# A change to a kernel

A Trainium2 kernel in Tile for eight cores. Each change is traced through the code before it is run; then its result is given, and at the end why.

## The inputs

From the reference program:

~~~python
kernel_name = 'mk_adaln_d1_jaxref_r4_37875c'
~~~

The reference program's inputs, by name, type and shape, before any split over the cores:

~~~text
L0_attn_x: bfloat16 [8, 1024, 256]
L0_attn_norm_w: bfloat16 [256]
L0_attn_in_proj_w: bfloat16 [1024, 256]
L0_attn_conv_w: bfloat16 [512, 4]
L0_attn_conv_b: bfloat16 [512]
L0_attn_x_proj_w: bfloat16 [48, 512]
L0_attn_dt_proj_w: bfloat16 [512, 16]
L0_attn_dt_proj_b: bfloat16 [512]
L0_attn_A_log: bfloat16 [512, 16]
L0_attn_D: bfloat16 [512]
L0_attn_out_proj_w: bfloat16 [256, 512]
L0_ffn_gate_w: bfloat16 [16, 256]
L0_ffn_ws_in: bfloat16 [256, 256]
L0_ffn_vs_in: bfloat16 [256, 256]
L0_ffn_ws_out: bfloat16 [256, 256]
L0_ffn_e_win: bfloat16 [16, 256, 128]
L0_ffn_e_vin: bfloat16 [16, 256, 128]
L0_ffn_e_wout: bfloat16 [16, 128, 256]
L0_c: bfloat16 [8, 256]
L0_wmod: bfloat16 [256, 1536]
~~~

## The kernel

This version passes the check below. Lines that stand in the diff are not repeated here, as marked.

~~~python
# ... lines 1 to 4 stand in the diff
F32R = mybir.dt.float32r
AL = mybir.AluOpType
# ... lines 7 to 16 stand in the diff
def kernel(tc, ins, outs):
    nc = tc.nc
# ... lines 19 to 51 stand in the diff
        G.dma_start(out=vecs[:, 0:2], in_=I["attn_norm_w"].rearrange("(k p) -> p k", p=128))
        G.dma_start(out=vecs[:, 2:6], in_=I["attn_conv_b"].rearrange("(k p) -> p k", p=128))
        G.dma_start(out=vecs[:, 6:10], in_=I["attn_dt_proj_b"].rearrange("(k p) -> p k", p=128))
        G.dma_start(out=vecs[:, 10:14], in_=I["attn_D"].rearrange("(k p) -> p k", p=128))
        xpw = C([48, 512], BF, "xpw")
        SY.dma_start(out=xpw[:], in_=I["attn_x_proj_w"])
        dpw = C([128, 4, 16], BF, "dpw")
# ... lines 59 to 64 stand in the diff
        SY.dma_start(out=gw[:], in_=I["ffn_gate_w"])
# ... lines 66 to 112 stand in the diff
                for k in range(2):
# ... lines 114 to 131 stand in the diff
            g_ = C([128, 256], F32, nm)
            V.tensor_scalar(sg[:], mod[:, m, :], 0.0, 2.0, AL.is_ge, AL.mult)
            V.tensor_scalar(sg[:], sg[:], -1.0, None, AL.add)
            V.tensor_tensor(g_[:], mod[:, m, :], sg[:], AL.mult)
# ... lines 136 to 169 stand in the diff
            P.transpose(pt[:, k * 16:(k + 1) * 16], gw[:, k * 128:(k + 1) * 128], idb[0:16, 0:16])
        V.tensor_copy(gT[:], pt[:, 0:32].rearrange("p (k m) -> p k m", k=2))
        ow = C([128, 4, 256], F32R, "ow")
        for k in range(4):
            pt = mm(BF, 512)
            for i in range(2):
                P.transpose(pt[:, i * 128:(i + 1) * 128], opw[:, i, k * 128:(k + 1) * 128], idb[:])
            V.tensor_tensor(ow[:, k, :], pt[:, 0:256], ga[:], AL.mult)
        Dd = C([128, 4, 128], F16, "Dd")
        for k in range(4):
# ... lines 180 to 398 stand in the diff
~~~

## The check

Each version is built for the chip and then run in the instruction-level simulator with its race detector on. The run must end, and the outputs must be finite and agree with the reference within bounds. A version can fail by a data race, a semaphore race, a deadlock, NaN or inf, wrong values, a read of memory that it has not written, or a refusal by the build. The simulator fills memory that was never written with NaN and refuses most reads of bytes that still belong to an earlier tile. Tile gives a tile its slot at its first write; tiles of one tag take their slots in the order in which the code first writes them, while other ready work may be reordered; a deadlock over slots is found when the kernel is built.

## Change 1, to the kernel above

~~~diff
--- before.py
+++ after.py
@@ -1,4 +1,5 @@
-from concourse import mybir, bass
+from contextlib import ExitStack
+from concourse import bass, mybir
 BF = mybir.dt.bfloat16
 F32 = mybir.dt.float32
 F16 = mybir.dt.float16
@@ -7,10 +8,12 @@
 AF = mybir.ActivationFunctionType
 ET = mybir.EngineType
 T = 1024
-CHUNKS = [512, 512]
-TMAX = max(CHUNKS)
+CHUNKS = [256, 256, 256, 256]
 NT = T // 128
+FT = 256
 EPS = 1e-5
+BIG = 3e38
+SET_EXP = "natural_log_exp_and_others"
 def input_shard_spec():
     ax = ("core_a", "core_b", "hbm")
     return {"L0_attn_x": (ax, None, None), "L0_c": (ax, None)}
@@ -19,33 +22,34 @@
     V, S_, G, P, SY = nc.vector, nc.scalar, nc.gpsimd, nc.tensor, nc.sync
     out = outs[0]
     I = {k[3:]: v[tuple(slice(None) for _ in v.shape)] for k, v in ins.items()}
-    from contextlib import ExitStack
     es = ExitStack()
     with es:
         const = es.enter_context(tc.tile_pool(name="const", bufs=1))
         wk = es.enter_context(tc.tile_pool(name="wk", bufs=2))
         dram = es.enter_context(tc.tile_pool(name="dram", bufs=1, space=bass.MemoryType.DRAM))
-        psb = es.enter_context(tc.psum_pool(name="psb", bufs=3))
+        psb = es.enter_context(tc.psum_pool(name="psb", bufs=2))
         psy = es.enter_context(tc.psum_pool(name="psy", bufs=1))
-        psm = es.enter_context(tc.psum_pool(name="psm", bufs=4))
+        psm = es.enter_context(tc.psum_pool(name="psm", bufs=3))
         pro_es = ExitStack()
         pro = pro_es.enter_context(tc.tile_pool(name="pro", bufs=1))
-        PRO = {"x_sb", "wmod", "win", "wsc", "h", "mod", "ca1", "gas", "gbs", "ga", "gb", "c3", "junk", "opw", "xpw", "dpw", "alog", "gw", "gbb"}
+        PRO = {"x_sb", "wmod", "win", "h", "mod", "ca1", "ga", "gb", "c3", "junk", "opw", "xpw", "dpw", "alog", "gw", "gbb"}
         def C(shape, dt, name):
             return (pro if name in PRO else const).tile(shape, dt, name=name)
-        late = []
-        def W(shape, dt, name, bufs=2):
-            return (late[0] if late else wk).tile(shape, dt, name=name, tag=name, bufs=bufs)
+        def W(shape, dt, name, bufs=2, pool=None):
+            return (pool or wk).tile(shape, dt, name=name, tag=name, bufs=bufs)
         def mm(dt=F32, cols=512):
             return psm.tile([128, cols], dt, name="mm", tag="mm")
+        c_sb = C([128, 2], BF, "c_sb")
+        SY.dma_start(out=c_sb[:], in_=I["c"][0].rearrange("(k p) -> p k", p=128))
         x_sb = C([128, NT, 256], BF, "x_sb")
-        SY.dma_start(out=x_sb[:], in_=I["attn_x"][0].rearrange("(i p) c -> p i c", p=128))
-        c_sb = C([128, 2], BF, "c_sb")
-        G.dma_start(out=c_sb[:], in_=I["c"][0].rearrange("(k p) -> p k", p=128))
+        xr = I["attn_x"][0].rearrange("(i p) c -> p i c", p=128)
+        SY.dma_start(out=x_sb[:, 0:2, :], in_=xr[:, 0:2, :])
         wmod = C([128, 2, 1536], BF, "wmod")
-        S_.dma_start(out=wmod[:], in_=I["wmod"].rearrange("(k p) n -> p k n", p=128))
+        wmr = I["wmod"].rearrange("(k p) n -> p k n", p=128)
+        SY.dma_start(out=wmod[:, :, 0:512], in_=wmr[:, :, 0:512])
         win = C([128, 8, 256], BF, "win")
-        SY.dma_start(out=win[:], in_=I["attn_in_proj_w"].rearrange("(i p) c -> p i c", p=128))
+        wir = I["attn_in_proj_w"].rearrange("(i p) c -> p i c", p=128)
+        SY.dma_start(out=win[:, 0:4, :], in_=wir[:, 0:4, :])
         cw = C([128, 4, 4], BF, "cw")
         SY.dma_start(out=cw[:], in_=I["attn_conv_w"].rearrange("(i p) k -> p i k", p=128))
         vecs = C([128, 14], BF, "vecs")
@@ -59,6 +63,9 @@
         SY.dma_start(out=dpw[:], in_=I["attn_dt_proj_w"].rearrange("(i p) r -> p i r", p=128))
         alog = C([128, 4, 16], BF, "alog")
         SY.dma_start(out=alog[:], in_=I["attn_A_log"].rearrange("(i p) r -> p i r", p=128))
+        SY.dma_start(out=x_sb[:, 2:8, :], in_=xr[:, 2:8, :])
+        SY.dma_start(out=win[:, 4:8, :], in_=wir[:, 4:8, :])
+        SY.dma_start(out=wmod[:, :, 512:1536], in_=wmr[:, :, 512:1536])
         opw = C([128, 2, 512], BF, "opw")
         SY.dma_start(out=opw[:], in_=I["attn_out_proj_w"].rearrange("(i p) d -> p i d", p=128))
         gw = C([16, 256], BF, "gw")
@@ -66,47 +73,38 @@
         fin = C([128, 18, 2, 128], BF, "fin")
         fvi = C([128, 18, 2, 128], BF, "fvi")
         fout = C([128, 18, 256], BF, "fout")
-        for k in range(2):
-            SY.dma_start(out=fin[:, 0:16, k, :], in_=I["ffn_e_win"][:, k * 128:(k + 1) * 128, :].rearrange("e p h -> p e h"))
-            SY.dma_start(out=fvi[:, 0:16, k, :], in_=I["ffn_e_vin"][:, k * 128:(k + 1) * 128, :].rearrange("e p h -> p e h"))
-            SY.dma_start(out=fin[:, 16:18, k, :], in_=I["ffn_ws_in"][k * 128:(k + 1) * 128, :].rearrange("p (e h) -> p e h", e=2))
-            SY.dma_start(out=fvi[:, 16:18, k, :], in_=I["ffn_vs_in"][k * 128:(k + 1) * 128, :].rearrange("p (e h) -> p e h", e=2))
         SY.dma_start(out=fout[:, 0:16, :], in_=I["ffn_e_wout"].rearrange("e h d -> h e d"))
         SY.dma_start(out=fout[:, 16:18, :], in_=I["ffn_ws_out"].rearrange("(e h) d -> h e d", e=2))
+        for k in range(2):
+            ks = slice(k * 128, (k + 1) * 128)
+            SY.dma_start(out=fin[:, 0:16, k, :], in_=I["ffn_e_win"][:, ks, :].rearrange("e p h -> p e h"))
+            SY.dma_start(out=fin[:, 16:18, k, :], in_=I["ffn_ws_in"][ks, :].rearrange("p (e h) -> p e h", e=2))
+            SY.dma_start(out=fvi[:, 0:16, k, :], in_=I["ffn_e_vin"][:, ks, :].rearrange("e p h -> p e h"))
+            SY.dma_start(out=fvi[:, 16:18, k, :], in_=I["ffn_vs_in"][ks, :].rearrange("p (e h) -> p e h", e=2))
         id32 = C([128, 128], F32, "id32")
         G.memset(id32[:], 0.0)
         G.affine_select(out=id32[:], in_=id32[:], compare_op=AL.not_equal, fill=1.0, base=0,
                         pattern=[[-1, 128]], channel_multiplier=1)
-        idr = C([128, 128], F32R, "idr")
-        V.tensor_copy(idr[:], id32[:])
         id16 = C([128, 128], F16, "id16")
         V.tensor_copy(id16[:], id32[:])
         idb = C([128, 128], BF, "idb")
         V.tensor_copy(idb[:], id32[:])
-        idx16 = C([128, 128, 16], F16, "idx16")
-        V.tensor_copy(idx16[:], id32[:].unsqueeze(2).to_broadcast([128, 128, 16]))
-        vec = C([128, 14], F32, "vec")
-        V.tensor_copy(vec[:], vecs[:])
         epst = C([128, 1], F32, "epst")
         V.memset(epst[:], EPS)
-        eng = tc.manual_schedule(engines={ET.Activation})
-        es.enter_context(eng)
+        act_es = ExitStack()
+        act_es.enter_context(tc.manual_schedule(engines={ET.Activation}))
         csil = C([128, 2], F32, "csil")
         S_.activation(csil[:], c_sb[:], AF.Silu)
-        A = C([128, 4, 16], F32, "A")
-        S_.activation(A[:], alog[:], AF.Exp)
-        V.tensor_scalar(A[:], A[:], -1.0, None, AL.mult)
         c3 = C([128, 2, 3, 128], BF, "c3")
-        ctmp = C([128, 2], F32, "ctmp")
-        rem = csil
+        ctmp = C([128, 2, 2], F32, "ctmp")
+        rem = csil[:]
         for j in range(3):
-            for k in range(2):
-                V.tensor_copy(c3[:, k, j, :], rem[:, k:k + 1].to_broadcast([128, 128]))
+            V.tensor_copy(c3[:, :, j, :], rem.unsqueeze(2).to_broadcast([128, 2, 128]))
             if j < 2:
-                V.tensor_tensor(ctmp[:] if j == 0 else ctmp[:], rem[:], c3[:, :, j, 0], AL.subtract)
-                rem = ctmp
+                V.tensor_tensor(ctmp[:, j, :], rem, c3[:, :, j, 0], AL.subtract)
+                rem = ctmp[:, j, :]
         mod = C([128, 6, 256], F32, "mod")
-        for n in range(3):
+        def mod_rows(n):
             pm = mm()
             i = 0
             for j in range(3):
@@ -114,18 +112,219 @@
                     P.matmul(pm[:], c3[:, k, j, :], wmod[:, k, n * 512:(n + 1) * 512], start=(i == 0), stop=(i == 5))
                     i += 1
             V.tensor_copy(mod[:, 2 * n:2 * n + 2, :], pm[:].rearrange("p (a b) -> p a b", a=2))
+        def rstd(dst, src, scale):
+            S_.activation(dst, src, AF.Ln, bias=epst[:, 0:1], scale=scale)
+            S_.activation(dst, dst, AF.Exp, scale=-0.5)
+        st = C([128, NT, 6], F32, "st")
+        mv = C([128, NT, 2], F32, "mv")
+        rs = C([128, NT], F32, "rs")
+        ss = C([128, NT], F32, "ss")
+        rr = C([128, NT], F32, "rr")
+        h = C([128, NT, 256], F32, "h")
+        junk = C([128, 256], BF, "junk")
+        ca1 = C([128, 256], F32, "ca1")
+        def ln1_stats(lo, hi):
+            for i in range(lo, hi):
+                V.bn_stats(st[:, i, :], x_sb[:, i, :])
+                V.bn_aggr(mv[:, i, :], st[:, i, :])
+            rstd(rs[:, lo:hi], mv[:, lo:hi, 1], 1.0)
+        def ln1_h(lo, hi, eng):
+            for i in range(lo, hi):
+                V.tensor_scalar(h[:, i, :], x_sb[:, i, :], mv[:, i, 0:1], rs[:, i:i + 1], AL.subtract, AL.mult)
+                eng.tensor_tensor(h[:, i, :], h[:, i, :], ca1[:], AL.mult)
+                eng.tensor_tensor(h[:, i, :], h[:, i, :], mod[:, 0, :], AL.add)
+        def ln1_rr(lo, hi):
+            for i in range(lo, hi):
+                S_.activation(junk[:], h[:, i, :], AF.Square, accum_out=ss[:, i:i + 1])
+            rstd(rr[:, lo:hi], ss[:, lo:hi], 1.0 / 256)
+        S_.preload_act_table_set(SET_EXP)
+        mod_rows(0)
+        ln1_stats(0, 2)
+        V.tensor_scalar(ca1[:], mod[:, 1, :], 1.0, None, AL.add)
+        ln1_h(0, 2, V)
+        ln1_rr(0, 2)
+        vec = C([128, 14], F32, "vec")
+        V.tensor_copy(vec[:], vecs[:])
+        cwf = C([128, 4, 4], F32, "cwf")
+        V.tensor_copy(cwf[:], cw[:])
+        wxi = C([128, 2, 4, 512], F16, "wxi")
+        wz = C([128, 2, 512], BF, "wz")
+        ev = 0
+        for k in range(4):
+            wsc = pro.tile([128, 4, 256], F16, name="wsc", tag="wsc", bufs=2)
+            for et in range(4):
+                V.tensor_scalar(wsc[:, et, :], win[:, et, :], cwf[:, et, k:k + 1], None, AL.mult)
+            for ck in range(2):
+                pt = mm(F16, 512)
+                for et in range(4):
+                    P.transpose(pt[:, et * 128:(et + 1) * 128], wsc[:, et, ck * 128:(ck + 1) * 128], id16[:])
+                (V.tensor_copy if ck else S_.copy)(wxi[:, ck, k, :], pt[:])
+        hT = C([128, 2, 3 + T], F16, "hT")
+        V.memset(hT[:, :, 0:3], 0.0)
+        def hT_tile(i):
+            hr = W([128, 256], F32, "hr")
+            V.tensor_scalar(hr[:], h[:, i, :], rr[:, i:i + 1], None, AL.mult)
+            pt = mm()
+            for ck in range(2):
+                P.transpose(pt[:, ck * 128:(ck + 1) * 128], hr[:, ck * 128:(ck + 1) * 128], id32[:])
+            S_.activation(hT[:, 0, 3 + i * 128:3 + (i + 1) * 128], pt[:, 0:128], AF.Copy, scale=vec[:, 0:1])
+            V.tensor_scalar(hT[:, 1, 3 + i * 128:3 + (i + 1) * 128], pt[:, 128:256], vec[:, 1:2], None, AL.mult)
+        A = C([128, 4, 16], F32, "A")
+        S_.activation(A[:], alog[:], AF.Exp)
+        V.tensor_scalar(A[:], A[:], -1.0, None, AL.mult)
+        idx16 = C([128, 128, 16], F16, "idx16")
+        V.tensor_copy(idx16[:], id16[:].unsqueeze(2).to_broadcast([128, 128, 16]))
+        xpT = C([128, 4, 48], BF, "xpT")
+        pt = mm(BF, 512)
+        for k in range(4):
+            P.transpose(pt[:, k * 128:k * 128 + 48], xpw[:, k * 128:(k + 1) * 128], idb[0:48, 0:48])
+        V.tensor_copy(xpT[:], pt[:].rearrange("p (k m) -> p k m", k=4)[:, :, 0:48])
+        dpT = C([16, 512], BF, "dpT")
+        pt = mm(BF, 512)
+        for k in range(4):
+            P.transpose(pt[0:16, k * 128:(k + 1) * 128], dpw[:, k, :], idb[:])
+        V.tensor_copy(dpT[:], pt[0:16, :])
+        for ck in range(2):
+            pt = mm(BF, 512)
+            for et in range(4):
+                P.transpose(pt[:, et * 128:(et + 1) * 128], win[:, 4 + et, ck * 128:(ck + 1) * 128], idb[:])
+            V.tensor_copy(wz[:, ck, :], pt[:])
+        carry = C([128, 4, 16], F32, "carry")
+        cdram = dram.tile([16, T], F16, name="cdram")
+        wdram = dram.tile([16, T], BF, name="wdram")
+        every = [dram.tile([8, FT, 256], BF, name="every%d" % j) for j in range(T // FT)]
+        class Ch:
+            pass
+        def pre(ci):
+            d = chs[ci]
+            t0, tcn = d.t0, d.tcn
+            n = tcn // 128
+            def CT(shape, dt, name):
+                return W(shape, dt, name, 2)
+            d.u = CT([128, 4, tcn], F16, "u")
+            d.sz = CT([128, 4, tcn], F16, "sz")
+            d.dg = CT([128, n, 128, 16], F16, "dg")
+            d.dl = CT([128, 4, tcn], F32, "dl")
+            d.duT = CT([128, n, 512], F16, "duT")
+            if ci == 0:
+                for i in range(n):
+                    hT_tile(i)
+            per = 512 // tcn
+            def conv_bank(ms):
+                pu = mm()
+                first = True
+                for j, m in enumerate(ms):
+                    for k in range(4):
+                        for ck in range(2):
+                            P.matmul(pu[:, j * tcn:(j + 1) * tcn], wxi[:, ck, k, m * 128:(m + 1) * 128], hT[:, ck, t0 + k:t0 + k + tcn],
+                                     start=first, stop=(m == ms[-1] and k == 3 and ck == 1))
+                            first = False
+                def act():
+                    for j, m in enumerate(ms):
+                        S_.activation(d.u[:, m, :], pu[:, j * tcn:(j + 1) * tcn], AF.Silu, bias=vec[:, 2 + m:3 + m])
+                return act
+            def z_bank(ms):
+                pz = mm()
+                first = True
+                for j, m in enumerate(ms):
+                    for ck in range(2):
+                        P.matmul(pz[:, j * tcn:(j + 1) * tcn], wz[:, ck, m * 128:(m + 1) * 128], hT[:, ck, 3 + t0:3 + t0 + tcn],
+                                 start=first, stop=(m == ms[-1] and ck == 1))
+                        first = False
+                def act():
+                    S_.activation(d.sz[:, ms[0]:ms[-1] + 1, :], pz[:].rearrange("p (m t) -> p m t", t=tcn), AF.Silu)
+                return act
+            groups = [list(range(m, m + per)) for m in range(0, 4, per)]
+            jobs = [(conv_bank, g) for g in groups] + [(z_bank, g) for g in groups]
+            acts = []
+            for ji, (f, g) in enumerate(jobs):
+                acts.append(f(g))
+                yield
+                if len(acts) == 3 or ji == len(jobs) - 1:
+                    for a in acts:
+                        a()
+                    acts = []
+                    if ji < len(jobs) - 1 and ci > 0:
+                        S_.preload_act_table_set(SET_EXP)
+                    yield
+            S_.preload_act_table_set(SET_EXP)
+            px = mm()
+            for k in range(4):
+                P.matmul(px[0:48, 0:tcn], xpT[:, k, :], d.u[:, k, :], start=(k == 0), stop=(k == 3))
+            dtT = W([16, FT], F16, "dtT", 1)
+            S_.copy(dtT[:, 0:tcn], px[0:16, 0:tcn])
+            Ct = W([48, FT], F16, "Ct", 1)
+            S_.copy(Ct[32:48, 0:tcn], px[32:48, 0:tcn])
+            SY.dma_start(out=cdram[:, t0:t0 + tcn], in_=Ct[32:48, 0:tcn])
+            yield
+            pb = mm()
+            for i in range(n):
+                for k in range(4):
+                    P.matmul(pb[:, i * 16:(i + 1) * 16], d.u[:, k, i * 128:(i + 1) * 128], xpT[:, k, 16:32], start=(i == 0 and k == 0), stop=(i == n - 1 and k == 3))
+            Bt = W([128, 4, 16], F16, "Bt")
+            V.tensor_copy(Bt[:, 0:n, :], pb[:, 0:n * 16].rearrange("p (i s) -> p i s", s=16))
+            yield
+            df = W([128, 4], F32, "df")
+            for mp in range(0, 4, 2):
+                pds = []
+                for m in (mp, mp + 1):
+                    pd = mm()
+                    P.matmul(pd[:, 0:tcn], dpT[:, m * 128:(m + 1) * 128], dtT[:, 0:tcn], start=True, stop=True)
+                    e_ = W([128, FT], F32, "e_")
+                    S_.activation(e_[:, 0:tcn], pd[:, 0:tcn], AF.Exp, bias=vec[:, 6 + m:7 + m])
+                    pds.append((m, pd, e_))
+                yield
+                for m, pd, e_ in pds:
+                    V.tensor_scalar(e_[:, 0:tcn], e_[:, 0:tcn], 1e13, None, AL.min)
+                    S_.activation(e_[:, 0:tcn], e_[:, 0:tcn], AF.Ln, bias=1.0)
+                yield
+                for m, pd, e_ in pds:
+                    V.scalar_tensor_tensor(d.dl[:, m, :], pd[:, 0:tcn], vec[:, 6 + m:7 + m], e_[:, 0:tcn], AL.add, AL.max)
+                    du = W([128, FT], F16, "du")
+                    V.tensor_tensor(du[:, 0:tcn], d.dl[:, m, :], d.u[:, m, :], AL.mult)
+                    if ci > 0:
+                        V.tensor_copy(df[:, m:m + 1], d.dl[:, m, 0:1])
+                    V.memset(d.dl[:, m, 0:1], BIG)
+                    pt = mm(F16, 512)
+                    for i in range(n):
+                        P.transpose(pt[:, i * 128:(i + 1) * 128], du[:, i * 128:(i + 1) * 128], id16[:])
+                    S_.copy(d.duT[:, :, m * 128:(m + 1) * 128], pt[:, 0:tcn].rearrange("p (i c) -> p i c", c=128))
+                    if m >= n:
+                        yield
+                    if m < n:
+                        V.tensor_tensor(d.dg[:, m, :, :], idx16[:], Bt[:, m, :].unsqueeze(1).to_broadcast([128, 128, 16]), AL.mult)
+                        yield
+            if ci > 0:
+                d.aC = W([128, 4, 16], F32, "aC")
+                V.tensor_tensor(d.aC[:], A[:], df[:].unsqueeze(2).to_broadcast([128, 4, 16]), AL.mult)
+                S_.activation(d.aC[:], d.aC[:], AF.Exp)
+            yield
+        chs = []
+        t0 = 0
+        for ci, tcn in enumerate(CHUNKS):
+            d = Ch()
+            d.t0, d.tcn, d.ci = t0, tcn, ci
+            chs.append(d)
+            t0 += tcn
+        for _ in pre(0):
+            pass
+        ln1_stats(2, NT)
+        ln1_h(2, NT, G)
+        ln1_rr(2, NT)
+        for i in range(2, NT):
+            hT_tile(i)
+        mod_rows(1)
+        mod_rows(2)
         pc = mm()
         for q in range(4):
             i = 0
             for j in range(3):
                 for k in range(2):
-                    P.matmul(pc[:, q:q + 1], wmod[:, k, 768 + q * 128:768 + (q + 1) * 128], c3[:, k, j, 0:1], start=(i == 0), stop=(i == 5))
+                    P.matmul(pc[:, q:q + 1], wmod[:, k, 768 + q * 128:768 + (q + 1) * 128], c3[:, k, j, 0:1], start=(q == 0 and i == 0), stop=(q == 3 and i == 5))
                     i += 1
         mcol = C([128, 4], F32, "mcol")
         V.tensor_copy(mcol[:], pc[:, 0:4])
         V.tensor_scalar(mcol[:, 2:4], mcol[:, 2:4], 1.0, None, AL.add)
-        ca1 = C([128, 256], F32, "ca1")
-        V.tensor_scalar(ca1[:], mod[:, 1, :], 1.0, None, AL.add)
         gat = []
         for nm, m in (("ga", 2), ("gb", 5)):
             sg = pro.tile([128, 256], F32, name="gsg", tag="gsg", bufs=1)
@@ -136,34 +335,13 @@
             V.scalar_tensor_tensor(g_[:], g_[:], 0.25, sg[:], AL.max, AL.mult)
             gat.append(g_)
         ga, gb = gat
-        cwf = C([128, 4, 4], F32, "cwf")
-        V.tensor_copy(cwf[:], cw[:])
-        wxi = C([128, 2, 4, 512], F16, "wxi")
-        wz = C([128, 2, 512], BF, "wz")
-        for k in range(4):
-            wsc = pro.tile([128, 4, 256], F16, name="wsc", tag="wsc", bufs=2)
-            for et in range(4):
-                V.tensor_scalar(wsc[:, et, :], win[:, et, :], cwf[:, et, k:k + 1], None, AL.mult)
-            for ck in range(2):
-                pt = mm(F16, 512)
-                for et in range(4):
-                    P.transpose(pt[:, et * 128:(et + 1) * 128], wsc[:, et, ck * 128:(ck + 1) * 128], id16[:])
-                (V.tensor_copy if k % 2 else S_.copy)(wxi[:, ck, k, :], pt[:])
-        for ck in range(2):
-            pt = mm(BF, 512)
-            for et in range(4):
-                P.transpose(pt[:, et * 128:(et + 1) * 128], win[:, 4 + et, ck * 128:(ck + 1) * 128], idb[:])
-            V.tensor_copy(wz[:, ck, :], pt[:])
-        xpT = C([128, 4, 48], BF, "xpT")
-        pt = mm(BF, 512)
-        for k in range(4):
-            P.transpose(pt[:, k * 128:k * 128 + 48], xpw[:, k * 128:(k + 1) * 128], idb[0:48, 0:48])
-        V.tensor_copy(xpT[:], pt[:].rearrange("p (k m) -> p k m", k=4)[:, :, 0:48])
-        dpT = C([16, 512], BF, "dpT")
-        pt = mm(BF, 512)
-        for k in range(4):
-            P.transpose(pt[0:16, k * 128:(k + 1) * 128], dpw[:, k, :], idb[:])
-        V.tensor_copy(dpT[:], pt[0:16, :])
+        res = C([128, NT, 256], F16, "res")
+        for i in range(NT):
+            rtmp = pro.tile([128, 256], F32, name="rtmp", tag="rtmp", bufs=2)
+            G.tensor_tensor(rtmp[:], h[:, i, :], ga[:], AL.mult)
+            G.tensor_tensor(res[:, i, :], rtmp[:], x_sb[:, i, :], AL.add)
+        idr = C([128, 128], F32R, "idr")
+        V.tensor_copy(idr[:], id32[:])
         gT = C([128, 2, 16], BF, "gT")
         pt = mm(BF, 512)
         for k in range(2):
@@ -180,219 +358,235 @@
             V.tensor_scalar(Dd[:, k, :], id16[:], vec[:, 10 + k:11 + k], None, AL.mult)
         gbb = C([128, 256], BF, "gbb")
         V.tensor_copy(gbb[:], gb[:])
-        for e in range(18):
-            G.tensor_tensor(fout[:, e, :], fout[:, e, :], gbb[:], AL.mult)
-        def rstd(dst, src, scale):
-            S_.activation(dst, src, AF.Ln, bias=epst[:, 0:1], scale=scale)
-            S_.activation(dst, dst, AF.Exp, scale=-0.5)
-        st = C([128, NT, 6], F32, "st")
-        mv = C([128, NT, 2], F32, "mv")
-        rs = C([128, NT], F32, "rs")
-        for i in range(NT):
-            V.bn_stats(st[:, i, :], x_sb[:, i, :])
-            V.bn_aggr(mv[:, i, :], st[:, i, :])
-        rstd(rs[:], mv[:, :, 1], 1.0)
-        h = C([128, NT, 256], F32, "h")
-        ss = C([128, NT], F32, "ss")
-        junk = C([128, 256], BF, "junk")
-        for i in range(NT):
-            V.tensor_scalar(h[:, i, :], x_sb[:, i, :], mv[:, i, 0:1], rs[:, i:i + 1], AL.subtract, AL.mult)
-            V.tensor_tensor(h[:, i, :], h[:, i, :], ca1[:], AL.mult)
-            V.tensor_tensor(h[:, i, :], h[:, i, :], mod[:, 0, :], AL.add)
-            S_.activation(junk[:], h[:, i, :], AF.Square, accum_out=ss[:, i:i + 1])
-        rr = C([128, NT], F32, "rr")
-        rstd(rr[:], ss[:], 1.0 / 256)
-        res = C([128, NT, 256], F16, "res")
-        for i in range(NT):
-            G.tensor_tensor(res[:, i, :], h[:, i, :], ga[:], AL.mult)
-            G.tensor_tensor(res[:, i, :], res[:, i, :], x_sb[:, i, :], AL.add)
-        hT = C([128, 2, 3 + T], F16, "hT")
-        V.memset(hT[:, :, 0:3], 0.0)
-        for i in range(NT):
-            hr = W([128, 256], F32, "hr")
-            V.tensor_scalar(hr[:], h[:, i, :], rr[:, i:i + 1], None, AL.mult)
-            pt = mm()
-            for ck in range(2):
-                P.transpose(pt[:, ck * 128:(ck + 1) * 128], hr[:, ck * 128:(ck + 1) * 128], id32[:])
-            for ck in range(2):
-                S_.activation(hT[:, ck, 3 + i * 128:3 + (i + 1) * 128], pt[:, ck * 128:(ck + 1) * 128], AF.Copy, scale=vec[:, ck:ck + 1])
-        carry = C([128, 4, 16], F32, "carry")
-        cdram = dram.tile([16, T], F16, name="cdram")
-        wdram = dram.tile([16, T], BF, name="wdram")
-        def pre(t0, tcn):
-            d = {}
-            n = tcn // 128
-            u = W([128, 4, TMAX], F16, "u")
-            sz = W([128, 4, TMAX], F16, "sz", 2)
+        for e in range(0, 18, 6):
+            V.tensor_tensor(fout[:, e:e + 6, :], fout[:, e:e + 6, :], gbb[:].unsqueeze(1).to_broadcast([128, 6, 256]), AL.mult)
+        act_es.close()
+        pro_es.close()
+        L = es.enter_context(tc.tile_pool(name="late", bufs=1, reuse_waits="tile"))
+        def LW(shape, dt, name, bufs=2):
+            return W(shape, dt, name, bufs, L)
+        es.enter_context(tc.manual_schedule(engines={ET.Activation, ET.DVE, ET.PE, ET.Pool}))
+        steps = []
+        for d in chs:
+            gsz = 1024 // d.tcn
+            d.k0 = len(steps)
             for m in range(4):
-                pu = mm()
-                i = 0
-                for k in range(4):
-                    for ck in range(2):
-                        P.matmul(pu[:, 0:tcn], wxi[:, ck, k, m * 128:(m + 1) * 128], hT[:, ck, t0 + k:t0 + k + tcn], start=(i == 0), stop=(i == 7))
-                        i += 1
-                S_.activation(u[:, m, 0:tcn], pu[:, 0:tcn], AF.Silu, bias=vec[:, 2 + m:3 + m])
-            for m in range(4):
-                pz = mm()
-                for ck in range(2):
-                    P.matmul(pz[:, 0:tcn], wz[:, ck, m * 128:(m + 1) * 128], hT[:, ck, 3 + t0:3 + t0 + tcn], start=(ck == 0), stop=(ck == 1))
-                S_.activation(sz[:, m, 0:tcn], pz[:, 0:tcn], AF.Silu)
-            px = mm()
-            for k in range(4):
-                P.matmul(px[0:48, 0:tcn], xpT[:, k, :], u[:, k, 0:tcn], start=(k == 0), stop=(k == 3))
-            dtT = W([16, TMAX], F16, "dtT")
-            V.tensor_copy(dtT[:, 0:tcn], px[0:16, 0:tcn])
-            Ct = W([48, TMAX], F16, "Ct", 1)
-            V.tensor_copy(Ct[32:48, 0:tcn], px[32:48, 0:tcn])
-            SY.dma_start(out=cdram[:, t0:t0 + tcn], in_=Ct[32:48, 0:tcn])
-            Cb = W([128, 16, TMAX], F16, "Cb", 1)
-            for g in range(4):
-                SY.dma_start(out=Cb[:, 4 * g:4 * g + 4, 0:tcn], in_=cdram[4 * g:4 * g + 4, t0:t0 + tcn].unsqueeze(0).to_broadcast([128, 4, tcn]))
-            dg = W([128, TMAX // 128, 128, 16], F16, "dg", 1)
-            for i in range(n):
-                pb = mm()
-                for k in range(4):
-                    P.matmul(pb[:, 0:16], u[:, k, i * 128:(i + 1) * 128], xpT[:, k, 16:32], start=(k == 0), stop=(k == 3))
-                Bt = W([128, 16], F16, "Bt")
-                V.tensor_copy(Bt[:], pb[:, 0:16])
-                V.tensor_tensor(dg[:, i, :, :], idx16[:], Bt[:].unsqueeze(1).to_broadcast([128, 128, 16]), AL.mult)
-            dl = W([128, 4, TMAX], F32, "dl", 1)
-            duT = W([128, TMAX // 128, 512], F16, "duT")
-            for m in range(4):
-                pd = mm()
-                P.matmul(pd[:, 0:tcn], dpT[:, m * 128:(m + 1) * 128], dtT[:, 0:tcn], start=True, stop=True)
-                e_ = W([128, TMAX], F32, "e_")
-                S_.activation(e_[:, 0:tcn], pd[:, 0:tcn], AF.Exp, bias=vec[:, 6 + m:7 + m])
-                V.tensor_scalar(e_[:, 0:tcn], e_[:, 0:tcn], 1e13, None, AL.min)
-                S_.activation(e_[:, 0:tcn], e_[:, 0:tcn], AF.Ln, bias=1.0)
-                V.scalar_tensor_tensor(dl[:, m, 0:tcn], pd[:, 0:tcn], vec[:, 6 + m:7 + m], e_[:, 0:tcn], AL.add, AL.max)
-                du = W([128, TMAX], F16, "du")
-                V.tensor_tensor(du[:, 0:tcn], dl[:, m, 0:tcn], u[:, m, 0:tcn], AL.mult)
-                pt = mm(F16, 512)
-                for i in range(n):
-                    P.transpose(pt[:, i * 128:(i + 1) * 128], du[:, i * 128:(i + 1) * 128], id16[:])
-                V.tensor_copy(duT[:, 0:n, m * 128:(m + 1) * 128], pt[:].rearrange("p (i c) -> p i c", c=128)[:, 0:n, :])
-            yg = W([128, 4, TMAX], F32R, "yg", 1)
-            return dict(u=u, sz=sz, Cb=Cb, dg=dg, dl=dl, duT=duT, yg=yg, t0=t0, tcn=tcn, n=n)
-        def scan_block(d, m, last):
-            t0, tcn, n = d["t0"], d["tcn"], d["n"]
-            py = psy.tile([128, 512], F32, name="py", tag="py")
-            P.matmul(py[:, 0:tcn], Dd[:, m, :], d["u"][:, m, 0:tcn], start=True, stop=False)
-            for s in range(16):
-                dA = W([128, TMAX], F32, "dA", 5)
-                S_.activation(dA[:, 0:tcn], d["dl"][:, m, 0:tcn], AF.Exp, scale=A[:, m, s:s + 1])
-                pb = psb.tile([128, 512], F32, name="pb", tag="pb")
-                for i in range(n):
-                    P.matmul(pb[:, i * 128:(i + 1) * 128], d["duT"][:, i, m * 128:(m + 1) * 128], d["dg"][:, i, :, s], start=True, stop=True)
-                st_ = W([128, TMAX], F32, "Sst", 4)
-                init = 0.0 if t0 == 0 else carry[:, m, s:s + 1]
-                V.tensor_tensor_scan(st_[:, 0:tcn], dA[:, 0:tcn], pb[:, 0:tcn], init, AL.mult, AL.add)
-                if not last:
-                    V.tensor_copy(carry[:, m, s:s + 1], st_[:, tcn - 1:tcn])
-                sc = W([128, TMAX], F32R, "sc", 3)
-                G.tensor_tensor(sc[:, 0:tcn], st_[:, 0:tcn], d["Cb"][:, s, 0:tcn], AL.mult)
-                P.matmul(py[:, 0:tcn], idr[:], sc[:, 0:tcn], start=False, stop=(s == 15))
-            V.tensor_tensor(d["yg"][:, m, 0:tcn], py[:, 0:tcn], d["sz"][:, m, 0:tcn], AL.mult)
-        FT = 256
-        def LW(shape, dt, name, bufs=2):
-            return L.tile(shape, dt, name=name, tag=name, bufs=bufs)
-        def mid(d, o):
-            t0, n = d["t0"] + o, FT // 128
-            x1 = LW([128, n, 256], F32, "x1", 2)
+                for g in range(16 // gsz):
+                    steps.append((d, m, g * gsz, gsz, g == 0, g == 16 // gsz - 1))
+            d.k1 = len(steps)
+        K = len(steps)
+        cst, dAt, pbt, sct = {}, {}, {}, {}
+        def load_c(k):
+            if k >= K:
+                return
+            d, m, s0, gs, fi, la = steps[k]
+            t = W([128, gs, d.tcn], F16, "cst", 4)
+            SY.dma_start(out=t[:], in_=cdram[s0:s0 + gs, d.t0:d.t0 + d.tcn].unsqueeze(0).to_broadcast([128, gs, d.tcn]))
+            cst[k] = t
+        def exps(k):
+            if k >= K:
+                return
+            d, m, s0, gs, fi, la = steps[k]
+            t = W([128, gs, d.tcn], F32, "dA", 3)
+            for j in range(gs):
+                S_.activation(t[:, j, :], d.dl[:, m, :], AF.Exp, scale=A[:, m, s0 + j:s0 + j + 1])
+            dAt[k] = t
+        def bmm(k):
+            if k >= K:
+                return
+            d, m, s0, gs, fi, la = steps[k]
+            n = d.tcn // 128
+            if fi and d.ci > 0:
+                V.tensor_tensor(d.aC[:, m, :], d.aC[:, m, :], carry[:, m, :], AL.mult)
+            t = psb.tile([128, gs, d.tcn], F32, name="pb", tag="pb")
+            perb = 512 // d.tcn
+            for b in range(2):
+                js = range(b * perb, (b + 1) * perb)
+                first = True
+                for j in js:
+                    for i in range(n):
+                        lastmm = (j == js[-1] and i == n - 1 and d.ci == 0)
+                        P.matmul(t[:, j, i * 128:(i + 1) * 128], d.duT[:, i, m * 128:(m + 1) * 128], d.dg[:, i, :, s0 + j], start=first, stop=lastmm)
+                        first = False
+                if d.ci > 0:
+                    P.matmul(t[:, js[0]:js[-1] + 1, 0], id32[:], d.aC[:, m, s0 + js[0]:s0 + js[-1] + 1], start=False, stop=True)
+            pbt[k] = t
+        def scan(k):
+            d, m, s0, gs, fi, la = steps[k]
+            t = W([128, gs, d.tcn], F32, "Sst", 2)
+            fl = lambda a: a[:].rearrange("p s t -> p (s t)")
+            V.tensor_tensor_scan(fl(t), fl(dAt.pop(k)), fl(pbt.pop(k)), 0.0, AL.mult, AL.add)
+            if d.ci < len(chs) - 1:
+                V.tensor_copy(carry[:, m, s0:s0 + gs], t[:, :, d.tcn - 1])
+            s = W([128, gs, d.tcn], F32R, "sc", 3)
+            G.tensor_tensor(s[:], t[:], cst.pop(k)[:], AL.mult)
+            sct[k] = s
+        def ysum(k):
+            if k < 0 or k >= K:
+                return
+            d, m, s0, gs, fi, la = steps[k]
+            if fi:
+                d.py = psy.tile([128, 512], F32, name="py", tag="py")
+                P.matmul(d.py[:, 0:d.tcn], Dd[:, m, :], d.u[:, m, :], start=True, stop=False)
+            s = sct.pop(k)
+            for j in range(gs):
+                P.matmul(d.py[:, 0:d.tcn], idr[:], s[:, j, :], start=False, stop=(la and j == gs - 1))
+        def ygate(k):
+            if k < 0 or k >= K:
+                return
+            d, m, s0, gs, fi, la = steps[k]
+            if la:
+                if m == 0:
+                    d.yg = W([128, 4, FT], F32R, "yg", 1)
+                V.tensor_tensor(d.yg[:, m, 0:d.tcn], d.py[:, 0:d.tcn], d.sz[:, m, :], AL.mult)
+        class Fx:
+            pass
+        def mid(f):
+            d, o = f.d, f.o
+            t0, n = d.t0 + o, FT // 128
+            f.t0, f.n = t0, n
+            f.x1 = LW([128, n, 256], F32, "x1", 2)
+            f.h2T = LW([128, 2, FT], F16, "h2T")
             mv2 = LW([128, n, 2], F32, "mv2")
-            h2T = LW([128, 2, FT], F16, "h2T")
             for i in range(n):
                 po = mm()
                 c0 = o + i * 128
                 for k in range(4):
-                    P.matmul(po[:, 0:256], d["yg"][:, k, c0:c0 + 128], ow[:, k, :], start=(k == 0), stop=(k == 3))
-                V.tensor_tensor(x1[:, i, :], po[:, 0:256], res[:, t0 // 128 + i, :], AL.add)
+                    P.matmul(po[:, 0:256], d.yg[:, k, c0:c0 + 128], ow[:, k, :], start=(k == 0), stop=False)
+                P.matmul(po[:, 0:256], id16[:], res[:, t0 // 128 + i, :], start=False, stop=True)
+                S_.copy(f.x1[:, i, :], po[:, 0:256])
+            yield
+            for i in range(n):
                 st2 = LW([128, 6], F32, "st2")
-                V.bn_stats(st2[:], x1[:, i, :])
+                V.bn_stats(st2[:], f.x1[:, i, :])
                 V.bn_aggr(mv2[:, i, :], st2[:])
             rs2 = LW([128, n], F32, "rs2")
             rstd(rs2[:], mv2[:, :, 1], 1.0)
-            cT = LW([16, FT], BF, "cT", 1)
+            yield
             for i in range(n):
                 xn = LW([128, 256], F32, "xn2")
-                V.tensor_scalar(xn[:], x1[:, i, :], mv2[:, i, 0:1], rs2[:, i:i + 1], AL.subtract, AL.mult)
+                V.tensor_scalar(xn[:], f.x1[:, i, :], mv2[:, i, 0:1], rs2[:, i:i + 1], AL.subtract, AL.mult)
                 pt = mm()
                 for ck in range(2):
                     P.transpose(pt[:, ck * 128:(ck + 1) * 128], xn[:, ck * 128:(ck + 1) * 128], id32[:])
                 for ck in range(2):
-                    V.tensor_scalar(h2T[:, ck, i * 128:(i + 1) * 128], pt[:, ck * 128:(ck + 1) * 128], mcol[:, 2 + ck:3 + ck], mcol[:, ck:ck + 1], AL.mult, AL.add)
-                pg = mm()
+                    S_.activation(f.h2T[:, ck, i * 128:(i + 1) * 128], pt[:, ck * 128:(ck + 1) * 128], AF.Identity, scale=mcol[:, 2 + ck:3 + ck], bias=mcol[:, ck:ck + 1])
+            yield
+            pg = mm()
+            for i in range(n):
                 for ck in range(2):
-                    P.matmul(pg[:, 0:16], h2T[:, ck, i * 128:(i + 1) * 128], gT[:, ck, :], start=(ck == 0), stop=(ck == 1))
-                lg = LW([128, 16], F32, "lg")
-                V.tensor_scalar(lg[:], pg[:, 0:16], 16.65, None, AL.min)
-                m8 = LW([128, 8], F32, "m8")
-                V.max(m8[:], lg[:])
-                V.memset(m8[:, 4:8], 1e9)
-                rp = LW([128, 16], F32, "rp")
-                V.match_replace(rp[:], m8[:], lg[:], 1e30)
-                sgm = LW([128, 16], F32, "sgm")
-                S_.activation(sgm[:], lg[:], AF.Exp, scale=-1.0)
-                V.tensor_scalar(sgm[:], sgm[:], 1.0, None, AL.add)
-                V.reciprocal(sgm[:], sgm[:])
-                sm = LW([128, 1], F32, "sm")
-                V.scalar_tensor_tensor(sgm[:], rp[:], 1e29, sgm[:], AL.is_ge, AL.mult, accum_out=sm[:])
-                V.reciprocal(sm[:], sm[:])
-                V.tensor_scalar(sgm[:], sgm[:], sm[:, 0:1], None, AL.mult)
-                pt2 = mm()
-                P.transpose(pt2[0:16, 0:128], sgm[:], id32[:])
-                V.tensor_copy(cT[:, i * 128:(i + 1) * 128], pt2[0:16, 0:128])
+                    P.matmul(pg[:, i * 16:(i + 1) * 16], f.h2T[:, ck, i * 128:(i + 1) * 128], gT[:, ck, :], start=(i == 0 and ck == 0), stop=(i == n - 1 and ck == 1))
+            lg = LW([128, n, 16], F32, "lg")
+            V.tensor_scalar(lg[:], pg[:, 0:n * 16].rearrange("p (i e) -> p i e", e=16), 16.65, None, AL.min)
+            rp = LW([128, n, 16], F32, "rp")
+            m8 = LW([128, n, 8], F32, "m8")
+            for i in range(n):
+                V.max(m8[:, i, :], lg[:, i, :])
+            V.memset(m8[:, :, 4:8], 1e9)
+            for i in range(n):
+                V.match_replace(rp[:, i, :], m8[:, i, :], lg[:, i, :], 1e30)
+            sgm = LW([128, n, 16], F32, "sgm")
+            S_.activation(sgm[:], lg[:], AF.Exp, scale=-1.0)
+            yield
+            V.tensor_scalar(sgm[:], sgm[:], 1.0, None, AL.add)
+            V.reciprocal(sgm[:], sgm[:])
+            V.scalar_tensor_tensor(sgm[:], rp[:], 1e29, sgm[:], AL.is_ge, AL.mult)
+            sm = LW([128, n], F32, "sm")
+            V.reduce_sum(sm[:], sgm[:], axis=mybir.AxisListType.X)
+            V.reciprocal(sm[:], sm[:])
+            V.tensor_tensor(sgm[:], sgm[:], sm[:].unsqueeze(2).to_broadcast([128, n, 16]), AL.mult)
+            pt2 = mm()
+            for i in range(n):
+                P.transpose(pt2[0:16, i * 128:(i + 1) * 128], sgm[:, i, :], id32[:])
+            cT = LW([16, FT], BF, "cT", 1)
+            S_.copy(cT[:], pt2[0:16, 0:FT])
             SY.dma_start(out=wdram[:, t0:t0 + FT], in_=cT[:])
-            cb = LW([128, 16, FT], BF, "cb", 1)
-            SY.dma_start(out=cb[:], in_=wdram[:, t0:t0 + FT].unsqueeze(0).to_broadcast([128, 16, FT]))
-            hv = LW([128, 18, FT], BF, "hv", 1)
-            return dict(x1=x1, h2T=h2T, cb=cb, hv=hv, t0=t0, n=n)
-        def ffn_units(f, lo, hi):
-            for e in range(lo, hi):
+            f.cb = LW([128, 16, FT], BF, "cb", 1)
+            SY.dma_start(out=f.cb[:], in_=wdram[:, t0:t0 + FT].unsqueeze(0).to_broadcast([128, 16, FT]))
+            f.hv = LW([128, 18, FT], BF, "hv", 1)
+            f.sl = {}
+            yield
+        def burst(f, us):
+            phs = []
+            for u in us:
                 ph = mm()
+                for j in range(2):
+                    e = 2 * u + j
+                    for ck in range(2):
+                        P.matmul(ph[:, j * FT:(j + 1) * FT], fin[:, e, ck, :], f.h2T[:, ck, :], start=(j == 0 and ck == 0), stop=(j == 1 and ck == 1))
+                phs.append(ph)
+            for u, ph in zip(us, phs):
+                sl = LW([128, 2, FT], BF, "sl", 5)
+                S_.activation(sl[:], ph[:].rearrange("p (j t) -> p j t", j=2), AF.Silu)
+                f.sl[u] = sl
+            S_.preload_act_table_set(SET_EXP)
+        def comb(f, u):
+            if u < 8:
+                G.tensor_tensor(f.sl[u][:], f.sl[u][:], f.cb[:, 2 * u:2 * u + 2, :], AL.mult)
+        def prod(f, u):
+            pv = mm()
+            for j in range(2):
+                e = 2 * u + j
                 for ck in range(2):
-                    P.matmul(ph[:, 0:FT], fin[:, e, ck, :], f["h2T"][:, ck, :], start=(ck == 0), stop=(ck == 1))
-                sl = LW([128, FT], BF, "sl", 3)
-                S_.activation(sl[:], ph[:, 0:FT], AF.Silu)
-                pv = mm()
-                for ck in range(2):
-                    P.matmul(pv[:, 0:FT], fvi[:, e, ck, :], f["h2T"][:, ck, :], start=(ck == 0), stop=(ck == 1))
-                V.tensor_tensor(f["hv"][:, e, :], sl[:], pv[:, 0:FT], AL.mult)
-                if e < 16:
-                    V.tensor_tensor(f["hv"][:, e, :], f["hv"][:, e, :], f["cb"][:, e, :], AL.mult)
-        def ffn_out(f):
-            t0, n = f["t0"], f["n"]
-            mine = LW([128, n, 256], BF, "mine", 2)
-            for i in range(n):
-                po = mm()
-                for e in range(18):
-                    P.matmul(po[:, 0:256], f["hv"][:, e, i * 128:(i + 1) * 128], fout[:, e, :], start=(e == 0), stop=(e == 17))
-                V.tensor_tensor(mine[:, i, :], po[:, 0:256], f["x1"][:, i, :], AL.add)
-            every = LW([128, 8, n, 256], BF, "every", 1)
-            with tc.collective(replica_groups=[list(range(8))], shared_outs=[every[:]], sems=1) as cc:
+                    P.matmul(pv[:, j * FT:(j + 1) * FT], fvi[:, e, ck, :], f.h2T[:, ck, :], start=(j == 0 and ck == 0), stop=(j == 1 and ck == 1))
+            V.tensor_tensor(f.hv[:, 2 * u:2 * u + 2, :], f.sl.pop(u)[:], pv[:].rearrange("p (j t) -> p j t", j=2), AL.mult)
+        def fout_tile(f, i):
+            if i == 0:
+                f.mine = LW([128, f.n, 256], BF, "mine", 2)
+            po = mm()
+            for e in range(18):
+                P.matmul(po[:, 0:256], f.hv[:, e, i * 128:(i + 1) * 128], fout[:, e, :], start=(e == 0), stop=(e == 17))
+            V.tensor_tensor(f.mine[:, i, :], po[:, 0:256], f.x1[:, i, :], AL.add)
+        def send(f):
+            ev_ = every[f.t0 // FT]
+            with tc.collective(replica_groups=[list(range(8))], shared_outs=[ev_[:]], sems=1) as cc:
                 (recv,) = cc.sems
-                inc = cc.remote_dma_broadcast_einops(every[:], mine[:], remote_sem=recv, repeat="R p i c -> S p R i c")
-                cc.wait_inc(recv, inc, acquire=[every[:]])
-            for r in range(8):
-                SY.dma_start(out=out[r, t0:t0 + FT, :].rearrange("(i p) c -> p i c", p=128), in_=every[:, r, :, :])
-        pro_es.close()
-        L = es.enter_context(tc.tile_pool(name="late", bufs=1, reuse_waits="tile"))
-        d0 = pre(0, CHUNKS[0])
-        for m in range(4):
-            scan_block(d0, m, False)
-        d1 = pre(CHUNKS[0], CHUNKS[1])
-        f0 = mid(d0, 0)
-        for m in range(4):
-            if m < 2:
-                ffn_units(f0, m * 9, m * 9 + 9)
-            else:
-                ffn_units(f1, (m - 2) * 9, (m - 2) * 9 + 9)
-            scan_block(d1, m, True)
-            if m == 1:
-                ffn_out(f0)
-                f1 = mid(d0, 256)
-        ffn_out(f1)
-        for o in (0, 256):
-            f = mid(d1, o)
-            ffn_units(f, 0, 18)
-            ffn_out(f)
+                inc = cc.remote_dma_broadcast_einops(ev_[:].rearrange("r (i p) c -> r i p c", p=128), f.mine[:], remote_sem=recv, repeat="R p i c -> S R i p c")
+                cc.wait_inc(recv, inc, acquire=[ev_[:]])
+            SY.dma_start(out=out[:, f.t0:f.t0 + FT, :], in_=ev_[:])
+        def ffn(f):
+            yield from mid(f)
+            for b in range(3):
+                us = [3 * b, 3 * b + 1, 3 * b + 2]
+                burst(f, us)
+                for u in us:
+                    comb(f, u)
+                yield
+                for u in us:
+                    prod(f, u)
+                    yield
+            for i in range(f.n):
+                fout_tile(f, i)
+                yield
+            send(f)
+        fs = []
+        for d in chs:
+            f = Fx()
+            f.d, f.o = d, 0
+            fs.append(f)
+        fill = [(0, 2, pre(1)), (chs[1].k0, 2, pre(2)), (chs[1].k0 + 6, 3, ffn(fs[0])),
+                (chs[2].k0, 2, pre(3)), (chs[2].k0 + 6, 3, ffn(fs[1])),
+                (chs[3].k0 + 3, 2, ffn(fs[2])), (K + 3, 2, ffn(fs[3]))]
+        def filler(k):
+            if fill and k >= fill[0][0]:
+                n = fill[0][1]
+                for _ in range(n):
+                    if fill and next(fill[0][2], "end") == "end":
+                        fill.pop(0)
+                        return
+        for k in range(3):
+            load_c(k)
+        exps(0)
+        exps(1)
+        bmm(0)
+        k = 0
+        while k < K + 4 or fill:
+            ygate(k - 3)
+            load_c(k + 3)
+            exps(k + 2)
+            bmm(k + 1)
+            if k < K:
+                scan(k)
+            ysum(k - 2)
+            filler(k)
+            k += 1
~~~

### Trace

1. Hunks in order.
- Header: `CHUNKS` becomes four of 256; `BIG` and `SET_EXP` are added.
- Pools: psb bufs 3→2 (its tile becomes `[128, gs, tcn]`), psm 4→3, psy 1.
- Loads: x_sb, wmod and win are split into column groups; fin/fvi/fout loads are reordered.
- Prologue: `ctmp` gains a dimension; LN1 is split into tiles 0:2 and 2:8; wxi, hT, A, idx16, xpT and dpT move; `pc` starts one group only; `res` uses `rtmp`.
- `pre` becomes a generator with pool tags u, sz, dg, dl, duT, e_, du, Bt, df, aC.
- Main part: `manual_schedule` over Activation, DVE, PE and Pool; steps with tags cst, dA, Sst, sc, yg; `ffn` generators; `filler` interleaves them; `every` moves to DRAM.

2. PSUM space. With tcn=256, `gsz = 1024 // d.tcn` is 4. The pb tile is 4×256×4 = 4096 B, two banks; two of them make 4. psy is 1 and psm is 3. Sum 8 of 8 banks: it fits.

3. SBUF space, roughly. Constants are about 59 KiB (fin, fvi and fout 9216 B each, wxi 8192, and so on). wk is about 86 KiB (dg 16, dA 12, sc 12, Sst 8, cst 8, dl 8 and smaller ones). pro is about 44 KiB and late about 33 KiB, not together. Near 190 KiB against the usable 208 KiB or so; no exact sum is needed.

4. Do shared-bank groups lose partial sums? In `conv_bank`, `start=first` is true once, at j=0, k=0, ck=0. The later columns (256:512) find clear bits and overwrite, then add. The Trainium skill's PSUM page names this idiom: first_mm only on the first matmul of the bank, with disjoint columns. In `bmm`, each bank b resets `first`; the two banks hold j=0,1 and j=2,3. The `id32` matmul adds `aC` to columns 0 and 256 of the bank with start=False, after those columns were written. The sums are preserved.

5. Does the flattened scan leak state between the four s segments? `V.memset(d.dl[:, m, 0:1], BIG)` follows the read for `du` and the copy into `df` on DVE. A is negative, so exp(A·3e38) is 0 and each segment starts from pb alone. Carry enters through aC = exp(A·df)·carry. `du` used the true delta. The arithmetic is the recurrence. The carry for (m, s) is read at the first group of m, before scan of that group rewrites it; the values are right.

6. Loaded slices before reads: `win[:, 0:4]` feeds wsc and `win[:, 4:8]` feeds wz; wmod 0:512 feeds `mod_rows(0)`. `pre(0)` reads hT through column 3+255, written by `hT_tile(0)` and `(1)`; columns 0:3 are memset. `pre(1)` runs after tiles 2..7. All bytes have a writer.

7. Length of `pre`, counted in yields, for n=2. Jobs are 2 conv and 2 z: a yield after each (4), plus one after the flush at ji=2 and one at ji=3, total 6. After `cdram` 7; after Bt 8. For each mp: after Exp, after Ln, one for each m, so 4, twice: 16. The final one: 17. The 18th `next` returns "end".

8. Hand run of `filler`. A chunk has 4·4 = 16 steps, so k0 = 0, 16, 32, 48 and K=64. `pre(1)` takes k=0..8, two calls each; it ends well before `exps(16)` at k=14. `pre(2)` has threshold 16 and takes k=16..24; call 18 falls at k=24, then `fill.pop(0); return`. The next entry `(chs[1].k0 + 6, 3, ffn(fs[0]))` has threshold 22, but `fill[0]` is pre(2) until k=24. So ffn(fs[0]) first runs at k=25.

9. Open mm slots in that window: three accumulate in `acts`, then are released by Silu; pds hold two and pt the third. `burst` holds three and Silu frees them before `prod`. The main steps use none of tag mm. No cycle arises there.

10. The tag yg: `d.yg = W([128, 4, FT], F32R, "yg", 1)`, one slot. yg of chunk 0 is filled by `ygate` for steps 3, 7, 11, 15, the last at k=18. Its only readers are in `mid`: `P.matmul(po[:, 0:256], d.yg[:, k, c0:c0 + 128], ...)`, issued at k=25. yg of chunk 1 is first written at the last step of m=0, step 19, in `ygate(k - 3)` at k=22. Can that write obtain the slot? The slot frees only after all accessors of chunk 0's yg, including the PE matmuls at k=25.

11. Can PE reach those matmuls while DVE stands at that write? `es.enter_context(tc.manual_schedule(engines={ET.Activation, ET.DVE, ET.PE, ET.Pool}))` covers both engines, so both keep the written order. At k=22 DVE has, in order, ygate(19), then scan(22). scan(22) is behind the blocked write. Pool's `G.tensor_tensor(s[:], t[:], ...)` for step 22 needs scan(22). PE at k=24 issues `ysum(22)`, which reads that sc. PE's mid matmuls at k=25 come after it. In addition bmm(24), issued at k=23, needs a pb slot: step 22's pb is freed by scan(22), so PE halts even earlier.

12. The loop closes: DVE ygate(19) waits for PE mid at k=25; PE waits at bmm(24) for scan(22); scan(22) waits behind ygate(19). If mid had begun at k=22 itself, PE would have needed only bmm(23) and ysum(20), both fed by scans up to 21, and the slot would free. The three-iteration delay from step 8 removes that escape. The count in step 7 is therefore decisive, and a recount of the `if m >= n: yield` and `if m < n: ... yield` pair gives one yield for each m, as before.

13. Other places, briefly. The same lateness repeats: pre(3) takes k=32..40, ffn(fs[1]) starts at k=41, while yg of chunk 2 is first written at k=38. `send` writes `every` in DRAM, one tensor for each chunk; `cc.wait_inc(..., acquire=[ev_[:]])` precedes the output load. The tile `x1` has two slots, enough for sequential ffn runs.

14. Weighing: the slot cycle on yg exists on every schedule that keeps the written order of DVE and PE, and it is found when the kernel is built, before any value is computed. No space or operand refusal stood out earlier. The remaining doubt is how strictly `manual_schedule` holds order, since its definition is not printed. The forecast is a deadlock over the single yg slot.

Verdict before the run: it deadlocks (chance of passing: 10 in 100).

### Result

The version deadlocked.

~~~text
concourse.bass_interp.DeadlockException: Deadlock detected!
Tile cst_1576 (needed by I-1577, InstDMACopy from kernel.py::384) is waiting for a slot of tag 'cst' (without tag= or offset=, a tile's tag is its name) of pool 'wk' (bufs=4); all of that tag's slots are held by cst_1396, cst_1446, cst_1486, cst_1535.
Tile py_1558 (needed by I-1559, InstMatmult from kernel.py::430) is waiting for a slot of tag 'py' (without tag= or offset=, a tile's tag is its name) of pool 'psy' (bufs=1); all of that tag's slots are held by py_1384.
Tile yg_1533 (needed by I-1534, InstTensorTensor from kernel.py::441) is waiting for a slot of tag 'yg' (without tag= or offset=, a tile's tag is its name) of pool 'wk' (bufs=1); all of that tag's slots are held by yg_960.
If the tiles on a line above must be live at the same time, raise bufs= for their tag or give some of them another tag.
Core 0, ins I-1554, InstTensorScalarPtr from kernel.py::418 deadlocked waiting for instruction I-1534, InstTensorTensor from kernel.py::441 to start in instruction I-1554
Core 0, ins I-1555, InstTensorCopy from kernel.py::420 deadlocked waiting for instruction I-1554, InstTensorScalarPtr from kernel.py::418 to complete in instruction I-1555
Core 0, ins I-1557, InstTensorTensor from kernel.py::422 deadlocked waiting for instruction I-1554, InstTensorScalarPtr from kernel.py::418 to complete in instruction I-1557
Core 0, ins I-1560, InstMatmult from kernel.py::433 deadlocked waiting for instruction I-1559, InstMatmult from kernel.py::430 to start in instruction I-1560
Core 0, ins I-1561, InstMatmult from kernel.py::433 deadlocked waiting for instruction I-1560, InstMatmult from kernel.py::433 to start in instruction I-1561
Core 0, ins I-1562, InstMatmult from kernel.py::433 deadlocked waiting for instruction I-1561, InstMatmult from kernel.py::433 to start in instruction I-1562
[cut]
~~~

## Trying a fix

Steps 10 to 12 found it: yg_1533, needed by I-1534, waits for the one slot of tag yg, held by yg_960, and scan I-1554 stands behind it. A second slot keeps the interleaving; reordering `fill` would disturb it. The cst and py lines follow from the stall.

~~~diff
--- before.py
+++ after.py
@@ -438,5 +438,5 @@
             if la:
                 if m == 0:
-                    d.yg = W([128, 4, FT], F32R, "yg", 1)
+                    d.yg = W([128, 4, FT], F32R, "yg", 2)
                 V.tensor_tensor(d.yg[:, m, 0:d.tcn], d.py[:, 0:d.tcn], d.sz[:, m, :], AL.mult)
         class Fx:
~~~

Chunk 1 takes the second slot at k=22. Chunk 2 asks at k=38, after the reads at k=25; chunk 3 asks at k=54, after those at k=41. The slot adds 4096 B, bringing wk near 91 KiB and the total near 195 KiB, under 208. Most of the other rotating tags free their slots earlier in order. What remains is a hidden fault in the values or in the collective into `every`, which this run never reached. Chance of passing: 77 in 100.

The patched version produced NaN or inf.

~~~text
concourse.bass_interp.WorkerFailure: Worker process crashed during simulation: 1 (exit code 1), 2 (exit code 1), 3 (exit code 1), 4 (exit code 1), 5 (exit code 1), 6 (exit code 1), 7 (exit code 1), 8 (exit code 1)
Worker 1 raised bass_rust.NonfiniteError: dt.float32@dl_329_set:[[1024, 128], [1, 256]]_scaled_and_biased has 128 nonfinite elements, 0.390625%
(The other workers' errors are in this exception's `raised`, and on stderr.)
~~~

### A second try, on top of the first

The first fault is gone: the slots resolved, and a fault that the deadlock hid now shows in the run. The message names a scaled and biased read of `dl` with partition step 1024, which is 4·256, over 256 columns; 128 nonfinite elements are one for each partition, 1 in 256. That is column 0, where `V.memset(d.dl[:, m, 0:1], BIG)` writes 3e38. In `exps` the activation forms A·3e38 before the exponential, and fp32 ends near 3.4e38, so every A below about -1.13 gives -inf. Step 5 took exp(A·3e38) as 0 and passed over the product. The added line `BIG = 3e38` is the fault. A repair can supply a constant whose product stays finite and whose exponential is still 0: 1e20 leaves wide room on both sides.

~~~diff
--- before.py
+++ after.py
@@ -13,5 +13,5 @@
 FT = 256
 EPS = 1e-5
-BIG = 3e38
+BIG = 1e20
 SET_EXP = "natural_log_exp_and_others"
 def input_shard_spec():
~~~

With 1e20 the product is finite for any magnitude of A below 3.4e18, and the exponential underflows to 0 for any above about 1e-18, so each segment still starts from pb alone. `df` and `du` read the true delta before the memset, and the only other reader of column 0 is `exps`, which is meant to take the constant. Space and slots are unchanged. The remaining risk lies in parts not yet reached: the accuracy of the carry through `aC`, and the collective into `every` with its race check. Chance of passing: 80 in 100.

The patched version passed the check.

The last run confirms both parts together: two `yg` slots clear the deadlock, as the run with the first patch showed, and `BIG = 1e20` removes the non-finite product. The first try is wrong in saying that the `py` line follows from the stall: it is a link of the cycle, and only the `cst` line follows. The second slot removes the cycle itself. The smaller `BIG` removes an overflow that the check refuses, while the exponential is meant to be 0 with either constant. Neither part was run on a chip. It spends 4096 B in each partition and gives up no overlap. `A` is still unbounded, so the second part holds for the drawn inputs, not for every `A_log`.

## Why change 1 failed

The deciding rule comes from the code and the message: the slot of a one-slot tag passes to the next tile only after the last use of the old one. Here the last readers of `yg_960` are matmuls on ordered PE, written after I-1559. I-1559 waits for the `py` slot held by `py_1384`, and the reader that would free that slot is I-1534 itself, the blocked `yg` write. These two waits close the cycle; scan I-1554 only stands behind it. Before the change there was also one `yg` slot, and `mid(d0, 256)` was written after chunk 1's first gates. Only Activation was ordered there, so the `po` matmuls on PE could move ahead.

The second rule comes from the run with two slots: the check refuses a non-finite scaled input to an activation, even where the exponential of it would be 0. By the Trainium skill's page "ScalarE: Activation LUTs", `exp` of -Inf gives 0, so this fault lay in the overflow that the check reports and not in the intended decay. Before the change no such constant was written into `dl`, and the carry entered the scan as its initial value.

On a chip. The build stops while the instructions are being ordered, so no program exists and nothing reaches a chip.

The trace in hindsight. The forecast was right. Step 10 carried it, and the counts of steps 7 and 8 recount correctly.

Step 11 is false in "so PE halts even earlier" at `bmm(24)`: PE already stops at k=22, at the `py` write of `ysum(20)`, I-1559.

Step 12 is false in "PE waits at bmm(24) for scan(22)", for the same reason. Its "and the slot would free" is false too: a `mid` begun at k=22 follows `ysum(20)`, which needs the `py` slot. Hence "The three-iteration delay from step 8 removes that escape" and "The count in step 7 is therefore decisive" fail too; the threshold 22 alone is too late (not run).

Step 5 judged the result of the exponential and missed that its scaled input overflows fp32, which the check refuses.

The doubt about `manual_schedule` in step 14 is settled by I-1554 waiting for I-1534 to start. Step 13's lateness at chunk 2 remains in the patched version, but with two slots the write at k=38 waits only for the readers of chunk 0's tile, issued at k=25.

To carry over. When a change puts DVE and PE in written order and interleaves later work, list for each tag the position of the new tile's first write and of the last use of the tile whose slot it takes; with one slot that is the tile just before. A use written later is a deadlock only if the use itself, or something its engine must first pass, waits for the blocked write, directly or through other instructions. Look for such a wait in PSUM tags such as `py` too, which can stop PE before that reader. For a large constant such as `BIG`, bound the product inside the activation as well as the result.
